# A change to a kernel

A Trainium2 kernel in raw Bass. Each change is traced through the code before it is run; then its result is given, and at the end why.

## The inputs

From the reference program:

~~~python
kernel_name = 'mk_adj_resnorm_d1_adj_512_e4be7f'
_drawn_inputs = setup_inputs
def setup_inputs(seed: int = 0):
    np.random.seed(seed)
    _w = jnp.asarray
    def _rec_inputs():
        import jax
        import jax.numpy as jnp
        _gk = jax.random.key(seed)
        x = 7.22e-05 + 1 * jax.random.normal(jax.random.fold_in(_gk, 1), (16, 1024, 512), jnp.float32)
        _a = jax.random.bernoulli(jax.random.fold_in(_gk, 2), 0.015625, (1024, 1024))
        _a = jnp.logical_or(_a, jnp.swapaxes(_a, -1, -2))
        _a = jnp.logical_or(_a, jnp.eye(1024, dtype=bool))
        _af = _a.astype(jnp.float32)
        adj = _af
        return x, adj
    x, adj = _rec_inputs()
    def _L0_gnn_setup():
        import jax, jax.numpy as jnp
        import numpy as np
        B, N, D = (8, 2048, 512)
        key = jax.random.key(seed)
        k1, k2, k3, k4, k5 = jax.random.split(key, 5)
        neuron_states = jax.random.normal(k1, (B, N, D), dtype=jnp.float32)
        adjacency = jax.random.randint(k2, (N, N), 0, 2).astype(jnp.float32)
        scale = 1.0 / np.sqrt(D)
        Wq = jax.random.normal(k3, (D, D), dtype=jnp.float32) * scale
        Wk = jax.random.normal(k4, (D, D), dtype=jnp.float32) * scale
        Wv = jax.random.normal(k5, (D, D), dtype=jnp.float32) * scale
        return {'neuron_states': neuron_states, 'adjacency': adjacency, 'Wq': Wq, 'Wk': Wk, 'Wv': Wv}
    _L0_gnn_all = _L0_gnn_setup()
    _L0_gnn_in = {k: v for k, v in _L0_gnn_all.items() if k in ('Wq', 'Wk', 'Wv', )}
    del _L0_gnn_all
    return {
        "x": x,
        "adj": adj,
        "L0_gnn_Wq": _L0_gnn_in["Wq"],
        "L0_gnn_Wk": _L0_gnn_in["Wk"],
        "L0_gnn_Wv": _L0_gnn_in["Wv"],
    }
def setup_inputs(seed=0):
    import zlib
    import numpy as np
    out = dict(_drawn_inputs(seed))
    spreads = {}
    factors = {}
    for name, (base, spread) in spreads.items():
        noise = np.random.default_rng([zlib.crc32(name.encode()), seed]).standard_normal(out[name].shape)
        drawn = base * np.exp(spread * noise) if base else spread * noise
        out[name] = jnp.asarray(drawn.astype(out[name].dtype))
    for name, factor in factors.items():
        out[name] = (out[name] * factor).astype(out[name].dtype)
    return out
~~~

## The kernel

This version passes the check below. Parts that the changes do not touch are left out, as marked.

~~~python
from contextlib import ExitStack
import concourse.bass as bass
from concourse import mybir
F32 = mybir.dt.float32
F32R = mybir.dt.float32r
ALU = mybir.AluOpType
ACT = mybir.ActivationFunctionType
AX = mybir.AxisListType
P = 128
BANK = 512
DMA = 16
EPS = 1e-5
X11, X12, X22, S1, S2, S3, S4 = range(7)
B11, B21, B22, T1, T2, T3, T4 = range(7)
LEFT = {1: X11, 2: X12, 3: S4, 4: X22, 5: S1, 6: S2, 7: S3}
RIGHT = {1: B11, 2: B21, 3: B22, 4: T4, 5: T1, 6: T2, 7: T3}
Y_ROUNDS = (1, 5, 2, 6, 4, 7, 3)
S_ROUNDS = (1, 6, 2, 7, 5, 4, 3)
V_ROUNDS = (1, 6, 2, 7, 5, 4, 3)
X_PIECES = (X22, X11, X12, S1, S3, S2, S4)
X_SUMS = (S1, S3, S2, S4)
def adjacency_attention_layernorm(nc, x, xT, adj, wq, wk, wvT, a_kept, w_kept, out):
    B, N, D = x.shape
    KD = D // P
    MT = N // P
    HALVES = N // BANK
    Q = 32
    HT = MT // 2
    assert D == BANK and HALVES == 2 and KD == 4 and MT == 8
    Y_COUNT = 14
    S_COUNT = 28
    V_COUNT = 14
    WSLOTS = 4
    COPIES = (P // Q) ** 2
    SQRING = 2
    CRING = 3
    RRING = 4
    with ExitStack() as ctx:
        def sb(name, shape, dt):
            return ctx.enter_context(nc.sbuf_tensor(name, shape, dt))
        def sem(name):
            return ctx.enter_context(nc.semaphore(name))
# ... lines 43 to 46 left out
        rel = sb("rel", [P, MT, N], F32)
        scr = sb("scr", [P, 6, N], F32)
# ... lines 49 to 52 left out
        block_sums = sb("block_sums", [P, N // Q], F32)
        quad_sums = sb("quad_sums", [P, MT, P // Q], F32)
# ... lines 55 to 61 left out
        banks = ctx.enter_context(nc.psum_tensor("banks", [P, 8, BANK], F32))
        bank = [banks[:, i, :] for i in range(8)]
        wqk_loaded = [sem(f"wqk_loaded{k}") for k in range(KD)]
        wv_loaded = sem("wv_loaded")
        x_loaded = [sem(f"x_loaded{n}") for n in range(2)]
# ... lines 67 to 70 left out
        w_stored = [sem(f"w_stored{i}") for i in range(WSLOTS)]
        a_loaded = sem("a_loaded")
        w_loaded = sem("w_loaded")
        const_set = sem("const_set")
        w_hi_made = sem("w_hi_made")
        w_split = sem("w_split")
        wv_sum = sem("wv_sum")
        wv_hi_made = sem("wv_hi_made")
        wv_split = sem("wv_split")
# ... lines 80 to 82 left out
        a_split = sem("a_split")
        x_hi_made = sem("x_hi_made")
        x_split = sem("x_split")
        x_sum = sem("x_sum")
        y_done = sem("y_done")
        y_p1 = sem("y_p1")
        y_w = sem("y_w")
        y_q = sem("y_q")
# ... lines 91 to 98 left out
        s_done = sem("s_done")
        s_p1 = sem("s_p1")
# ... lines 101 to 125 left out
        blocks_summed = sem("blocks_summed")
        quads_placed = sem("quads_placed")
# ... lines 128 to 144 left out
        adj_slot = {0: 0, 1: 1, 4: 2, 5: 3, 2: 4, 3: 5, 6: 0, 7: 1}
        x_raw = scr[:, 0:4, :]
        def raw_block(n, d):
            return x_raw[:, 2 * d:2 * d + 2, n * BANK:(n + 1) * BANK]
        x21_raw = raw_block(1, 0)
        raw_of = {X11: raw_block(0, 0), X12: raw_block(0, 1), X22: raw_block(1, 1)}
        raw_of.update({S1: raw_of[X22], S3: x21_raw, S2: raw_of[X11], S4: raw_of[X12]})
        x_place = {q: i + 1 for i, q in enumerate(X_PIECES)}
        x_sum_place = {q: i + 1 for i, q in enumerate(X_SUMS)}
        def c11(i):
            return rel[:, i, 0:BANK]
        def c12(i):
            return rel[:, i, BANK:N]
        def c21(i):
            return rel[:, HT + i, 0:BANK]
# ... lines 160 to 177 left out
        V_BLOCKS = ((0, 0), (1, 1), (1, 0), (0, 1))
# ... lines 179 to 184 left out
        def v_count(b, k, i):
            return b * V_COUNT + (2 * V_ROUNDS.index(k) + i + 1)
# ... lines 187 to 195 left out
        ADDED = len(added_order)
        SQUARES = len(square_order)
# ... lines 198 to 201 left out
        w_stage = rel[:, :, :].rearrange("p m (a n) -> p (m a) n", n=BANK)
        wq_raw, wk_raw, a_sums = (w_stage[:, KD * i:KD * (i + 1), :] for i in (0, 2, 3))
        def staged(first):
            return yv[:, first * BANK:(first + KD) * BANK].rearrange("p (i n) -> p i n", n=BANK)
        wq_hi, wq_lo, wk_hi, wk_lo = (staged(first) for first in (0, 8, 12, 22))
        wv_raw = res
        def wv_block(d, e):
            return wv_raw[:, 2 * d:2 * d + 2, e * 2 * P:(e + 1) * 2 * P]
        def wv_sum_block(i):
            return w_stage[:, 8 + 2 * i, :].rearrange("p (d e) -> p d e", d=2)
        wv_raw_of = {B11: wv_block(0, 0), B21: wv_block(1, 0), B22: wv_block(1, 1),
                     T1: wv_sum_block(0), T2: wv_sum_block(1), T3: wv_block(0, 1), T4: wv_block(1, 0)}
        WV_PIECES = (B11, B21, B22, T1, T3, T2, T4)
        WV_SUMS = (T1, T3, T2, T4)
        wv_slot = [squares[:, :, :], square_sum[:, :, :], v_raw[:, 0:2, :], v_raw[:, 2:4, :]]
        w_kept_v = w_kept.rearrange("p (h q n) -> p q h n", h=2, n=BANK)
        def wv_part(i, h):
            return wv_slot[i % WSLOTS][:, h, :].rearrange("p (d e) -> p d e", d=2)
        def w_v(w):
            return w.rearrange("(k p) d -> p k d", p=P)
        A_BANK = 4
        def a_block(d, e):
            return banks[:, A_BANK + 2 * d:A_BANK + 2 * d + 2, e * 2 * P:(e + 1) * 2 * P]
        def a_sum_block(i):
# ... lines 226 to 229 left out
        A_PIECES = (B11, T1, B21, T2, T4, T3, B22)
        A_SUMS = (T1, T3, T2, T4)
        A_HI = (B11, B21, B22, T1, T2, T4, T3)
# ... lines 233 to 235 left out
        def cols(i):
            return slice(i * P, (i + 1) * P)
        block = ctx.enter_context(nc.Block())
        @block.sync
        def _(sp):
            def load_adj(m):
                sp.dma_start(scr[:, adj_slot[m], :], adj_v[:, m, :]).then_inc(adj_loaded[m], DMA)
            def load_x(b):
                for n in (1, 0):
                    rows = slice(n * BANK, (n + 1) * BANK)
                    sp.dma_start(x_raw[:, :, rows], xT_v[b, :, :, rows]).then_inc(x_loaded[n], DMA)
            def load_res(b, t):
                sp.dma_start(res[:, t % RRING, :], x_v[b, :, t, :]).then_inc(res_loaded[t % RRING], DMA)
            for k in range(KD):
                sp.dma_start(wq_raw[:, k, :], w_v(wq)[:, k, :]).then_inc(wqk_loaded[k], DMA)
                sp.dma_start(wk_raw[:, k, :], w_v(wk)[:, k, :]).then_inc(wqk_loaded[k], DMA)
            load_x(0)
            for h in range(2):
                sp.dma_start(wv_raw[:, 2 * h:2 * h + 2, :], w_v(wvT)[:, 2 * h:2 * h + 2, :]).then_inc(wv_loaded, DMA)
            load_adj(2)
            load_adj(3)
            def store_wv(i):
                sp.wait_ge(wv_split, i + 1)
                sp.dma_start(w_kept_v[:, WV_PIECES[i], :, :], wv_slot[i % WSLOTS]).then_inc(w_stored[i % WSLOTS], DMA)
            for i in range(3):
                store_wv(i)
            def store(b, t):
                sp.wait_ge(normed, b * MT + (t + 1))
                sp.dma_start(out_v[b, :, t, :], res[:, t % RRING, :]).then_inc(out_stored[t % RRING], DMA)
            def wait_stored(b, t):
                sp.wait_ge(out_stored[t % RRING], b * (2 * DMA) + (t // RRING + 1) * DMA)
            def batch(b, first, last):
                sp.wait_ge(x_split, b * 7 + 7)
                for m in (0, 1, 4, 5):
                    load_adj(m)
                if first:
                    sp.wait_ge(a_split, 7)
                    sp.dma_start(a_kept, aw[:, :].bitcast(F32)).then_inc(a_stored, DMA)
                    for i in range(3, 7):
                        store_wv(i)
                    for t in range(RRING):
                        load_res(0, t)
                    for i in range(WSLOTS):
                        sp.wait_ge(w_stored[i], 2 * DMA if i < 3 else DMA)
                    sp.wait_ge(a_stored, DMA)
                sp.wait_ge(y_done, b * Y_COUNT + Y_COUNT)
                sp.dma_start(aw[:, :].bitcast(F32), w_kept).then_inc(w_loaded, DMA)
                sp.wait_ge(s_m12, b * HT + 1)
                load_adj(6)
                sp.wait_ge(s_m12, b * HT + 2)
                load_adj(7)
                if not last:
                    sp.wait_ge(s_m21, b * HT + HT)
                    sp.wait_ge(s_m22, b * HT + HT)
                    load_x(b + 1)
                    sp.wait_ge(s_m12, b * HT + HT)
                    load_adj(2)
                    load_adj(3)
                    sp.wait_ge(v_done, b * V_COUNT + V_COUNT)
                    sp.dma_start(aw[:, :].bitcast(F32), a_kept).then_inc(a_loaded, DMA)
                for t in range(MT):
                    store(b, t)
                    if t > 0:
                        wait_stored(b, t - 1)
                        if t - 1 < RRING:
                            load_res(b, t - 1 + RRING)
                        elif not last:
                            load_res(b + 1, t - 1 - RRING)
                wait_stored(b, MT - 1)
                if not last:
                    load_res(b + 1, MT - 1 - RRING)
# ... lines 307 to 311 left out
        def _(pe):
            def product(bank_ap, pairs, first, ready=None):
                on = not first
                for i, ((l_hi, l_lo), (r_hi, r_lo)) in enumerate(pairs):
# ... lines 316 to 318 left out
                    pe.matmul(bank_ap, l_hi, r_lo, start=False, stop=False, skip_group_check=on)
                    mm = pe.matmul(bank_ap, l_lo, r_hi, start=False, stop=i == len(pairs) - 1, skip_group_check=on)
                return mm
            for k in range(KD):
                pe.wait_ge(w_split, 2 * k + 2)
                for j in range(KD):
                    l_hi, l_lo = wq_hi[:, k, cols(j)], wq_lo[:, k, cols(j)]
# ... lines 326 to 331 left out
            def y_products(b):
                pe.wait_ge(a_loaded, b * DMA + DMA)
                for k in Y_ROUNDS:
                    left, right = LEFT[k], RIGHT[k]
                    pe.wait_ge(x_split, b * 7 + x_place[left])
                    pe.wait_ge(a_split, a_place[right])
                    if k == 6:
                        pe.wait_ge(a_sum, a_sum_place[T3])
                    for j in range(2):
                        if k == 1:
# ... lines 342 to 417 left out
            def outputs(b):
                v_order = (4, 5, 6, 7, 0, 1, 2, 3)
                for t in range(MT):
# ... lines 421 to 427 left out
                    product(bank[t],
                            [((chunk_hi[c][:, m, :], chunk_lo[c][:, m, :]), (v_hi[:, m, :], v_lo[:, m, :]))
                             for m in v_order], True, ready).then_inc(o_done, 1)
            def batch(b):
                y_products(b)
                s_products(b, 0)
                s_products(b, 1)
                v_products(b)
                outputs(b)
            with pe.Fori(0, B) as b:
                batch(b)
        @block.scalar
        def _(act):
            def x_piece(b, q):
                if q == X22:
                    act.wait_ge(x_loaded[1], b * DMA + DMA)
                elif q in (X11, X12):
                    act.wait_ge(x_loaded[0], b * DMA + DMA)
                else:
                    act.wait_ge(x_sum, b * 4 + x_sum_place[q])
                act.activation(x_hi[:, q, :, :], raw_of[q], ACT.Copy).then_inc(x_hi_made, 1)
            for k in range(KD):
                act.wait_ge(wqk_loaded[k], 2 * DMA)
                act.activation(wq_hi[:, k, :], wq_raw[:, k, :], ACT.Copy).then_inc(w_hi_made, 1)
                act.activation(wk_hi[:, k, :], wk_raw[:, k, :], ACT.Copy).then_inc(w_hi_made, 1)
            for q in (X22, X11, X12):
                x_piece(0, q)
            def wv_hi_piece(i):
                q = WV_PIECES[i]
                if q in WV_SUMS:
                    act.wait_ge(wv_sum, WV_SUMS.index(q) + 1)
                else:
                    act.wait_ge(wv_loaded, 2 * DMA)
                if i >= WSLOTS:
                    act.wait_ge(w_stored[i - WSLOTS], DMA)
                act.activation(wv_part(i, 0).bitcast(F32R), wv_raw_of[q], ACT.Copy).then_inc(wv_hi_made, 1)
            def a_hi_piece(q):
                if q in A_SUMS:
                    act.wait_ge(a_sum, a_sum_place[q])
                else:
                    act.wait_ge(a_done, 2 if q == B11 else KD)
                act.activation(a_hi[:, q, :, :], a_raw_of[q], ACT.Copy).then_inc(a_hi_made, 1)
            x_piece(0, S1)
            for i in range(3):
                wv_hi_piece(i)
            act.wait_ge(a_done, 2)
            act.activation(a12_raw, a_block(0, 1), ACT.Copy)
            for q in (B11, B21, B22, T1):
                a_hi_piece(q)
            x_piece(0, S3)
            a_hi_piece(T2)
            def y_hi_piece(b, q, j, source):
                act.activation(y_hi[:, q, j, :], source, ACT.Copy).then_inc(y_hi_made[q], 1)
            def y_first(b):
                for j in range(2):
                    act.wait_ge(y_done, y_count(b, 1, j))
                    act.activation(y_p1_raw[j], y_bank["a"][j], ACT.Copy).then_inc(y_p1, 1)
            def y_blocks(b, first):
                for j in range(2):
                    act.wait_ge(y_done, y_count(b, 2, j))
                    act.activation(y_c11_raw[j], y_bank["a"][j], ACT.Copy).then_inc(y_c11, 1)
                    y_hi_piece(b, B11, j, y_bank["a"][j])
                if first:
                    for i in range(3, 7):
                        wv_hi_piece(i)
                for j in range(2):
                    act.wait_ge(y_done, y_count(b, 4, j))
                    y_hi_piece(b, T3, j, y_bank["b"][j])
                for j in range(2):
                    act.wait_ge(y_t2, b * 2 + (j + 1))
                    y_hi_piece(b, T2, j, y_t2_raw[j])
                for j in range(2):
                    act.wait_ge(y_c22, b * 2 + (j + 1))
                    y_hi_piece(b, B22, j, y_b22_raw[j])
                for j in range(2):
                    act.wait_ge(y_c12, b * 2 + (j + 1))
                    y_hi_piece(b, B21, j, y_b21_raw[j])
            def y_t1_block(b, j):
                act.wait_ge(y_t1, b * 2 + (j + 1))
                y_hi_piece(b, T1, j, y_t1_raw[j])
            def y_last_block(b):
                for j in range(2):
                    act.wait_ge(y_t4, b * 2 + (j + 1))
                    y_hi_piece(b, T4, j, y_t4_raw[j])
            def s_copy(b, i):
                act.wait_ge(s_done, s_count(b, 1, i))
                act.activation(c21(i), s_bank[i // 2]["a"][i % 2], ACT.Copy).then_inc(s_p1, 1)
            def square(b, name, i):
                act.wait_ge(masked_sem[name], b * HT + (i + 1))
# ... lines 517 to 524 left out
            def chunk(b, t):
                if t < CRING:
                    act.wait_ge(s_done, b * S_COUNT + S_COUNT)
                    for masked in (s_m11, s_m22, s_m21, s_m12):
                        act.wait_ge(masked, b * HT + HT)
                else:
                    act.wait_ge(o_done, b * MT + (t - CRING + 1))
                act.activation(chunk_hi[t % CRING], rel[:, :, cols(t)], ACT.Copy).then_inc(chunk_hi_made, 1)
            def v_copy(b, i):
                act.wait_ge(v_done, v_count(b, 1, i))
                act.activation(v_p1_raw[i], v_bank["a"][i], ACT.Copy).then_inc(v_p1, 1)
            def v_hi_piece(b, block, i):
                if block == (0, 0):
                    act.wait_ge(v_done, v_count(b, 2, i))
                    source = v_bank["a"][i]
                if block == (1, 1):
                    act.wait_ge(v_c22, b * 2 + (i + 1))
                    source = v_c22_raw[i]
                if block == (1, 0):
                    act.wait_ge(v_c21, b * 2 + (i + 1))
                    source = v_p1_raw[i]
                if block == (0, 1):
                    act.wait_ge(v_c12, b * 2 + (i + 1))
                    source = v_u2_raw[i]
                act.activation(v_block(v_hi, *block, i), pair_of(source), ACT.Copy).then_inc(v_hi_made, 1)
            def batch(b, first, last):
                if not first:
                    y_first(b)
                y_blocks(b, first)
                if first:
                    for i in range(WSLOTS):
                        act.wait_ge(w_stored[i], 2 * DMA if i < 3 else DMA)
                s_copy(b, 0)
                y_t1_block(b, 0)
                s_copy(b, 1)
                y_t1_block(b, 1)
                y_last_block(b)
                for name, i in square_order[0:6]:
                    square(b, name, i)
                s_copy(b, 2)
                s_copy(b, 3)
                for name, i in square_order[6:SQUARES - 1]:
                    square(b, name, i)
                v_copy(b, 0)
                square(b, *square_order[SQUARES - 1])
                v_copy(b, 1)
                chunk(b, 0)
                v_hi_piece(b, (0, 0), 0)
                chunk(b, 1)
                v_hi_piece(b, (0, 0), 1)
                chunk(b, 2)
                for block in V_BLOCKS[1:]:
                    for i in range(2):
                        v_hi_piece(b, block, i)
                for t in range(MT):
                    if not last:
                        for q in {0: (X22,), 1: (X11, X12), 2: (S1,), 3: (S3,), 4: (S2,), 5: (S4,)}.get(t, ()):
                            x_piece(b + 1, q)
                    if t + CRING < MT:
                        chunk(b, t + CRING)
            y_first(0)
            x_piece(0, S2)
            for q in (T4, T3):
                a_hi_piece(q)
            x_piece(0, S4)
            batch(0, True, False)
            with act.Fori(1, B - 1) as b:
                batch(b, False, False)
            batch(B - 1, False, True)
        @block.vector
        def _(dve):
            def x_piece(b, q):
                dve.wait_ge(x_hi_made, b * 7 + x_place[q])
                dve.tensor_tensor(x_lo[:, q, :, :], raw_of[q], x_hi[:, q, :, :].bitcast(F32),
                                  ALU.subtract).then_inc(x_split, 1)
            for k in range(KD):
                dve.wait_ge(w_hi_made, 2 * k + 1)
                dve.tensor_tensor(wq_lo[:, k, :], wq_raw[:, k, :], wq_hi[:, k, :].bitcast(F32),
                                  ALU.subtract).then_inc(w_split, 1)
                dve.wait_ge(w_hi_made, 2 * k + 2)
                dve.tensor_tensor(wk_lo[:, k, :], wk_raw[:, k, :], wk_hi[:, k, :].bitcast(F32),
                                  ALU.subtract).then_inc(w_split, 1)
            for q in (X22, X11, X12):
                x_piece(0, q)
            def a_sum_of(q):
                if q == T1:
                    dve.wait_ge(a_hi_made, a_hi_place[B11])
                    dve.tensor_tensor(a_raw_of[T1], a12_raw, a_block(0, 0), ALU.subtract).then_inc(a_sum, 1)
                if q == T3:
                    dve.wait_ge(a_hi_made, a_hi_place[B22])
                    dve.tensor_tensor(a_raw_of[T3], a_block(1, 1), a12_raw, ALU.subtract).then_inc(a_sum, 1)
                if q == T2:
                    dve.wait_ge(a_sum, a_sum_place[T1])
                    dve.tensor_tensor(a_raw_of[T2], a_block(1, 1), a_raw_of[T1], ALU.subtract).then_inc(a_sum, 1)
                if q == T4:
                    dve.wait_ge(a_sum, a_sum_place[T2])
                    dve.tensor_tensor(a_raw_of[T4], a_raw_of[T2], a_block(1, 0), ALU.subtract).then_inc(a_sum, 1)
            def a_lo_piece(q):
                dve.wait_ge(a_hi_made, a_hi_place[q])
                dve.tensor_tensor(a_lo[:, q, :, :], a_raw_of[q], a_hi[:, q, :, :].bitcast(F32),
                                  ALU.subtract).then_inc(a_split, 1)
            x_piece(0, S1)
            a_sum_of(T1)
            a_lo_piece(B11)
            a_sum_of(T3)
            a_lo_piece(T1)
            a_sum_of(T2)
            a_lo_piece(B21)
            a_sum_of(T4)
            a_lo_piece(T2)
            x_piece(0, S3)
            x_piece(0, S2)
            def y_lo_piece(b, q, j, source):
                dve.wait_ge(y_hi_made[q], b * 2 + (j + 1))
                dve.tensor_tensor(y_lo[:, q, j, :], source, y_hi[:, q, j, :].bitcast(F32),
                                  ALU.subtract).then_inc(y_split[q], 1)
            def y_first(b):
                bb = y_bank["b"]
                for j in range(2):
                    dve.wait_ge(y_p1, b * 2 + (j + 1))
                    dve.wait_ge(y_done, y_count(b, 5, j))
                    dve.tensor_tensor(y_b22_raw[j], bb[j], y_p1_raw[j], ALU.add).then_inc(y_w, 1)
            def y_blocks(b, first):
                a, bb, c = y_bank["a"], y_bank["b"], y_bank["c"]
                for j in range(2):
                    y_lo_piece(b, B11, j, a[j])
                if first:
                    dve.wait_ge(a_split, 7)
                for j in range(2):
                    dve.wait_ge(y_w, b * 2 + (j + 1))
                    dve.wait_ge(y_done, y_count(b, 6, j))
                    dve.tensor_tensor(y_b21_raw[j], c[j], y_b22_raw[j], ALU.add).then_inc(y_q, 1)
                for j in range(2):
                    dve.wait_ge(y_c11, b * 2 + (j + 1))
                    dve.wait_ge(y_hi_made[T3], b * 2 + (j + 1))
                    dve.tensor_tensor(y_t2_raw[j], bb[j], y_c11_raw[j], ALU.add).then_inc(y_t2, 1)
                    y_lo_piece(b, T3, j, bb[j])
                for j in range(2):
                    y_lo_piece(b, T2, j, y_t2_raw[j])
                for j in range(2):
                    dve.wait_ge(y_done, y_count(b, 7, j))
                    dve.tensor_tensor(y_b22_raw[j], c[j], y_b22_raw[j], ALU.add).then_inc(y_c22, 1)
                for j in range(2):
                    dve.wait_ge(y_q, b * 2 + (j + 1))
                    dve.wait_ge(y_done, y_count(b, 3, j))
                    dve.tensor_tensor(y_b21_raw[j], a[j], y_b21_raw[j], ALU.add).then_inc(y_c12, 1)
                for j in range(2):
                    y_lo_piece(b, B21, j, y_b21_raw[j])
# ... lines 673 to 710 left out
            def v_lo_piece(b, block, i, source):
                dve.wait_ge(v_hi_made, b * 8 + (2 * V_BLOCKS.index(block) + i + 1))
                dve.tensor_tensor(v_block(v_lo, *block, i), pair_of(source), v_block(v_hi, *block, i).bitcast(F32),
                                  ALU.subtract).then_inc(v_split, 1)
            def v_sum(b, k, i):
                a, bb, c = (v_bank[n][i] for n in ("a", "b", "c"))
                if k == 6:
                    dve.wait_ge(v_p1, b * 2 + (i + 1))
                    dve.wait_ge(v_done, v_count(b, 6, i))
                    dve.tensor_tensor(v_u2_raw[i], c, v_p1_raw[i], ALU.add).then_inc(v_u2, 1)
                if k == 7:
                    dve.wait_ge(blocks_turned, b * HALVES + (HALVES + HALVES))
                    dve.wait_ge(v_done, v_count(b, 7, i))
                    dve.tensor_tensor(v_c22_raw[i], c, v_p1_raw[i], ALU.add).then_inc(v_r, 1)
                if k == 5:
                    dve.wait_ge(v_r, b * 2 + (i + 1))
                    dve.wait_ge(v_done, v_count(b, 5, i))
                    dve.tensor_tensor(v_c22_raw[i], bb, v_c22_raw[i], ALU.add).then_inc(v_c22, 1)
                if k == 4:
                    dve.wait_ge(v_done, v_count(b, 4, i))
                    dve.tensor_tensor(v_p1_raw[i], c, v_p1_raw[i], ALU.add).then_inc(v_c21, 1)
                if k == 3:
                    dve.wait_ge(v_u2, b * 2 + (i + 1))
                    dve.wait_ge(v_done, v_count(b, 3, i))
                    dve.tensor_tensor(v_u2_raw[i], bb, v_u2_raw[i], ALU.add).then_inc(v_c12, 1)
            def chunk(b, t):
                dve.wait_ge(chunk_hi_made, b * MT + (t + 1))
                dve.tensor_tensor(chunk_lo[t % CRING], rel[:, :, cols(t)], chunk_hi[t % CRING].bitcast(F32),
                                  ALU.subtract).then_inc(chunk_split, 1)
            def turn_squares(b):
                dve.wait_ge(square_added, b * ADDED + (ADDED + SQRING))
                for h in range(HALVES):
                    dve.transpose(squares[:, h, :], square_sum[:, h, :]).then_inc(blocks_turned, 1)
            def norms(b):
                dve.wait_ge(blocks_turned, b * HALVES + (HALVES + HALVES))
                dve.tensor_reduce(block_sums[:, :], squares[:, :, :].rearrange("p h (c q) -> p (h c) q", q=Q),
                                  AX.X, ALU.add).then_inc(blocks_summed, 1)
                dve.wait_ge(blocks_summed, b + 1)
                for to in range(P // Q):
                    for of in range(P // Q):
                        dve.tensor_copy(quad_sums[Q * to:Q * (to + 1), :, of],
                                        block_sums[Q * of:Q * (of + 1), to::P // Q]).then_inc(quads_placed, 1)
                dve.wait_ge(quads_placed, b * COPIES + COPIES)
                dve.tensor_reduce(norm2[:, :], quad_sums[:, :, :], AX.X, ALU.add).then_inc(norm2_made, 1)
            def output(b, t):
                slot = t % RRING
                dve.wait_ge(res_loaded[slot], b * (2 * DMA) + (t // RRING + 1) * DMA)
                dve.wait_ge(rnorm_made, b + 1)
                dve.wait_ge(o_done, b * MT + (t + 1))
                dve.scalar_tensor_tensor(out=res[:, slot, :], in0=bank[t], scalar=rnorm[:, t:t + 1],
                                         in1=res[:, slot, :], op0=ALU.mult, op1=ALU.add).then_inc(o_taken, 1)
                dve.wait_ge(o_taken, b * MT + (t + 1 + MT))
                dve.bn_stats(stats[:, :], res[:, slot, :])
                dve.drain()
                dve.bn_aggr(mean_var[:, :], stats[:, :]).then_inc(mean_var_made, 1)
                dve.wait_ge(mean_var_made, b * MT + (t + 1))
                dve.tensor_scalar(var_eps[:, :], mean_var[:, 1:2], EPS, None, ALU.add).then_inc(var_made, 1)
            def normalise(b, t):
                slot = t % RRING
                dve.wait_ge(rstd_made, b * MT + (t + 1))
                dve.tensor_scalar(res[:, slot, :], res[:, slot, :], mean_var[:, 0:1], rstd[:, 0:1],
                                  ALU.subtract, ALU.mult).then_inc(normed, 1)
            def batch(b, first, last):
                if not first:
                    y_first(b)
                y_blocks(b, first)
                s_blocks(b, 0)
                s_blocks(b, 1)
                v_sum(b, 6, 0)
                v_sum(b, 6, 1)
                chunk(b, 0)
                v_lo_piece(b, (0, 0), 0, v_bank["a"][0])
                v_lo_piece(b, (0, 0), 1, v_bank["a"][1])
                turn_squares(b)
                v_sum(b, 7, 0)
                v_sum(b, 7, 1)
                v_sum(b, 5, 0)
                chunk(b, 1)
                v_sum(b, 5, 1)
                for i in range(2):
                    v_lo_piece(b, (1, 1), i, v_c22_raw[i])
                for i in range(2):
                    v_sum(b, 4, i)
                for i in range(2):
                    v_lo_piece(b, (1, 0), i, v_p1_raw[i])
                for i in range(2):
                    v_sum(b, 3, i)
                for i in range(2):
                    v_lo_piece(b, (0, 1), i, v_u2_raw[i])
                chunk(b, 2)
                norms(b)
                for t in range(MT):
                    if not last:
                        for q in {0: (X22,), 1: (X11, X12), 2: (S1,), 3: (S3,), 4: (S2,), 5: (S4,)}.get(t, ()):
                            x_piece(b + 1, q)
                    output(b, t)
                    if t + CRING < MT:
                        chunk(b, t + CRING)
                    normalise(b, t)
            y_first(0)
            for q in (T4, T3, B22):
                a_lo_piece(q)
            x_piece(0, S4)
            batch(0, True, False)
            with dve.Fori(1, B - 1) as b:
                batch(b, False, False)
            batch(B - 1, False, True)
        @block.gpsimd
        def _(pool):
            pool.memset(minus_half[:, :], -0.5).then_inc(const_set, 1)
            pool.sem_inc(o_taken, MT)
            pool.sem_inc(square_added, SQRING)
            pool.sem_inc(blocks_turned, HALVES)
            pool.sem_inc(a_loaded, DMA)
            pool.wait_ge(const_set, 1)
            def x_sum_of(b, q):
                if q == S1:
                    pool.wait_ge(x_split, b * 7 + x_place[X22])
                    pool.tensor_tensor(raw_of[S1], x21_raw, raw_of[X22], ALU.add).then_inc(x_sum, 1)
                if q == S3:
                    pool.wait_ge(x_sum, b * 4 + x_sum_place[S1])
                    pool.wait_ge(x_loaded[0], b * DMA + DMA)
                    pool.tensor_tensor(raw_of[S3], raw_of[X11], x21_raw, ALU.subtract).then_inc(x_sum, 1)
                if q == S2:
                    pool.wait_ge(x_split, b * 7 + x_place[X11])
                    pool.wait_ge(x_sum, b * 4 + x_sum_place[S3])
                    pool.tensor_tensor(raw_of[S2], raw_of[S1], raw_of[X11], ALU.subtract).then_inc(x_sum, 1)
                if q == S4:
                    pool.wait_ge(x_split, b * 7 + x_place[X12])
                    pool.wait_ge(x_sum, b * 4 + x_sum_place[S2])
                    pool.tensor_tensor(raw_of[S4], raw_of[X12], raw_of[S2], ALU.subtract).then_inc(x_sum, 1)
            for q in X_SUMS:
                x_sum_of(0, q)
            def wv_lo_piece(i):
                pool.wait_ge(wv_hi_made, i + 1)
                pool.tensor_tensor(wv_part(i, 1).bitcast(F32R), wv_raw_of[WV_PIECES[i]], wv_part(i, 0),
                                   ALU.subtract).then_inc(wv_split, 1)
            for i in range(3):
                wv_lo_piece(i)
            pool.tensor_tensor(wv_raw_of[T1], wv_block(0, 1), wv_block(0, 0), ALU.subtract).then_inc(wv_sum, 1)
            pool.wait_ge(wv_sum, 1)
            pool.tensor_tensor(wv_raw_of[T3], wv_block(1, 1), wv_block(0, 1), ALU.subtract).then_inc(wv_sum, 1)
            pool.tensor_tensor(wv_raw_of[T2], wv_block(1, 1), wv_raw_of[T1], ALU.subtract).then_inc(wv_sum, 1)
            pool.wait_ge(wv_sum, 3)
            pool.wait_ge(wv_split, 2)
            pool.tensor_tensor(wv_raw_of[T4], wv_block(1, 0), wv_raw_of[T2], ALU.subtract).then_inc(wv_sum, 1)
            for i in range(3, 7):
                wv_lo_piece(i)
# ... lines 859 to 865 left out
            def y_lo_piece(b, q, j, source):
                pool.wait_ge(y_hi_made[q], b * 2 + (j + 1))
                pool.tensor_tensor(y_lo[:, q, j, :], source, y_hi[:, q, j, :].bitcast(F32),
                                   ALU.subtract).then_inc(y_split[q], 1)
            def y_blocks(b):
                t1_raw(b, 0)
                t1_raw(b, 1)
                y_lo_piece(b, T1, 0, y_t1_raw[0])
                t4_raw(b, 0)
                y_lo_piece(b, T1, 1, y_t1_raw[1])
                t4_raw(b, 1)
                y_lo_piece(b, T4, 0, y_t4_raw[0])
                y_lo_piece(b, T4, 1, y_t4_raw[1])
# ... lines 879 to 882 left out
            def add_square(b, name, i):
# ... lines 884 to 887 left out
                pool.tensor_tensor(square_sum[:, h, :], square_sum[:, h, :], squares[:, n % SQRING, :],
                                   ALU.add).then_inc(square_added, 1)
            def s_blocks(b):
                for name, i in square_order:
                    if name == "m22" and i % 2 == 0:
                        mask22(b, i)
                        mask22(b, i + 1)
                    if (name, i) not in firsts:
                        add_square(b, name, i)
            def power_norm(b):
                pool.wait_ge(norm2_made, b + 1)
                pool.tensor_tensor(rnorm[:, :], norm2[:, :], minus_half[:, :], ALU.pow).then_inc(rnorm_made, 1)
            def power_var(b, t):
                pool.wait_ge(var_made, b * MT + (t + 1))
                pool.tensor_tensor(rstd[:, :], var_eps[:, :], minus_half[:, 0:1], ALU.pow).then_inc(rstd_made, 1)
            def batch(b, last):
                y_blocks(b)
                s_blocks(b)
                power_norm(b)
                if not last:
                    x_sum_of(b + 1, S1)
                    x_sum_of(b + 1, S3)
                power_var(b, 0)
                if not last:
                    x_sum_of(b + 1, S2)
                power_var(b, 1)
                if not last:
                    x_sum_of(b + 1, S4)
                for t in range(2, MT):
                    power_var(b, t)
            with pool.Fori(0, B - 1) as b:
                batch(b, False)
            batch(B - 1, True)
def kernel(x, adj, L0_gnn_Wq, L0_gnn_Wk, L0_gnn_Wv):
# ... lines 922 to 934 left out
    args = [nc.dram_tensor(name, a.shape, mybir.dt.from_np(a.dtype), kind="ExternalInput").ap()
            for name, a in arrays.items()]
    a_kept = nc.dram_tensor("a_kept", (P, 14 * BANK), F32).ap()
    w_kept = nc.dram_tensor("w_kept", (P, 14 * BANK), F32).ap()
    out = nc.dram_tensor("out", x.shape, mybir.dt.from_np(x.dtype), kind="ExternalOutput").ap()
# ... lines 940 to 943 left out
~~~

## The check

Each version is built for the chip and then run in the instruction-level simulator with its race detector on. The run must end, and the outputs must be finite and agree with the reference within bounds. A version can fail by a data race, a semaphore race, a deadlock, NaN or inf, wrong values, a read of memory that it has not written, or a refusal by the build. The simulator fills memory that was never written with NaN and refuses most reads of bytes that still belong to an earlier tile. The race detector takes semaphore waits and drains, with what follows from them, as order. Queue order serves between TensorE's matmuls and transposes, except in the row-tile case below; on another engine it does not order a compute instruction's write after an earlier compute instruction's read, whatever the distance. It also counts as data races, when nothing orders them, two engines on one PSUM bank and 32-partition quadrant, reads included; two matmuls from different row tiles of one tiling mode into one bank and quadrant; and two Pool instructions in which different Q7 cores both read or both write the same 16 partitions, the cores being counted from each operand's start partition. A wait on an engine's compute instruction covers its earlier compute instructions. Most reads of SBUF or PSUM bytes last written under another tensor's name are refused, padding included.

## Change 1, to the kernel above

~~~diff
--- before.py
+++ after.py
@@ -2,6 +2,7 @@
 import concourse.bass as bass
 from concourse import mybir
 F32 = mybir.dt.float32
+BF16 = mybir.dt.bfloat16
 F32R = mybir.dt.float32r
 ALU = mybir.AluOpType
 ACT = mybir.ActivationFunctionType
@@ -17,7 +18,7 @@
 Y_ROUNDS = (1, 5, 2, 6, 4, 7, 3)
 S_ROUNDS = (1, 6, 2, 7, 5, 4, 3)
 V_ROUNDS = (1, 6, 2, 7, 5, 4, 3)
-X_PIECES = (X22, X11, X12, S1, S3, S2, S4)
+X_PIECES = (X22, X11, S1, X12, S3, S2, S4)
 X_SUMS = (S1, S3, S2, S4)
 def adjacency_attention_layernorm(nc, x, xT, adj, wq, wk, wvT, a_kept, w_kept, out):
     B, N, D = x.shape
@@ -31,6 +32,7 @@
     S_COUNT = 28
     V_COUNT = 14
     WSLOTS = 4
+    IDLE_PRODUCTS = 11
     COPIES = (P // Q) ** 2
     SQRING = 2
     CRING = 3
@@ -72,6 +74,7 @@
         a_loaded = sem("a_loaded")
         w_loaded = sem("w_loaded")
         const_set = sem("const_set")
+        zeros_set = sem("zeros_set")
         w_hi_made = sem("w_hi_made")
         w_split = sem("w_split")
         wv_sum = sem("wv_sum")
@@ -84,6 +87,7 @@
         x_hi_made = sem("x_hi_made")
         x_split = sem("x_split")
         x_sum = sem("x_sum")
+        first_sum = {q: sem(f"first_sum{q}") for q in (S1, S2, S3, S4)}
         y_done = sem("y_done")
         y_p1 = sem("y_p1")
         y_w = sem("y_w")
@@ -148,9 +152,10 @@
             return x_raw[:, 2 * d:2 * d + 2, n * BANK:(n + 1) * BANK]
         x21_raw = raw_block(1, 0)
         raw_of = {X11: raw_block(0, 0), X12: raw_block(0, 1), X22: raw_block(1, 1)}
-        raw_of.update({S1: raw_of[X22], S3: x21_raw, S2: raw_of[X11], S4: raw_of[X12]})
+        raw_of.update({S1: raw_of[X22], S3: x21_raw, S2: raw_of[X22], S4: raw_of[X12]})
         x_place = {q: i + 1 for i, q in enumerate(X_PIECES)}
         x_sum_place = {q: i + 1 for i, q in enumerate(X_SUMS)}
+        X_IN_TILE = {0: (X22, X11), 1: (S1,), 2: (X12,), 3: (S3,), 4: (S2,), 5: (S4,)}
         def c11(i):
             return rel[:, i, 0:BANK]
         def c12(i):
@@ -219,6 +224,7 @@
             return wv_slot[i % WSLOTS][:, h, :].rearrange("p (d e) -> p d e", d=2)
         def w_v(w):
             return w.rearrange("(k p) d -> p k d", p=P)
+        zeros = w_stage[:, KD, :].bitcast(BF16)
         A_BANK = 4
         def a_block(d, e):
             return banks[:, A_BANK + 2 * d:A_BANK + 2 * d + 2, e * 2 * P:(e + 1) * 2 * P]
@@ -257,8 +263,6 @@
             def store_wv(i):
                 sp.wait_ge(wv_split, i + 1)
                 sp.dma_start(w_kept_v[:, WV_PIECES[i], :, :], wv_slot[i % WSLOTS]).then_inc(w_stored[i % WSLOTS], DMA)
-            for i in range(3):
-                store_wv(i)
             def store(b, t):
                 sp.wait_ge(normed, b * MT + (t + 1))
                 sp.dma_start(out_v[b, :, t, :], res[:, t % RRING, :]).then_inc(out_stored[t % RRING], DMA)
@@ -269,10 +273,10 @@
                 for m in (0, 1, 4, 5):
                     load_adj(m)
                 if first:
+                    for i in range(7):
+                        store_wv(i)
                     sp.wait_ge(a_split, 7)
                     sp.dma_start(a_kept, aw[:, :].bitcast(F32)).then_inc(a_stored, DMA)
-                    for i in range(3, 7):
-                        store_wv(i)
                     for t in range(RRING):
                         load_res(0, t)
                     for i in range(WSLOTS):
@@ -319,6 +323,9 @@
                     pe.matmul(bank_ap, l_hi, r_lo, start=False, stop=False, skip_group_check=on)
                     mm = pe.matmul(bank_ap, l_lo, r_hi, start=False, stop=i == len(pairs) - 1, skip_group_check=on)
                 return mm
+            pe.wait_ge(zeros_set, 1)
+            for i in range(IDLE_PRODUCTS):
+                pe.matmul(bank[0], zeros[:, 0:P], zeros[:, 0:BANK], start=True, stop=True)
             for k in range(KD):
                 pe.wait_ge(w_split, 2 * k + 2)
                 for j in range(KD):
@@ -438,11 +445,13 @@
                 batch(b)
         @block.scalar
         def _(act):
-            def x_piece(b, q):
+            def x_piece(b, q, first=False):
                 if q == X22:
                     act.wait_ge(x_loaded[1], b * DMA + DMA)
                 elif q in (X11, X12):
                     act.wait_ge(x_loaded[0], b * DMA + DMA)
+                elif first:
+                    act.wait_ge(first_sum[q], 1)
                 else:
                     act.wait_ge(x_sum, b * 4 + x_sum_place[q])
                 act.activation(x_hi[:, q, :, :], raw_of[q], ACT.Copy).then_inc(x_hi_made, 1)
@@ -450,8 +459,6 @@
                 act.wait_ge(wqk_loaded[k], 2 * DMA)
                 act.activation(wq_hi[:, k, :], wq_raw[:, k, :], ACT.Copy).then_inc(w_hi_made, 1)
                 act.activation(wk_hi[:, k, :], wk_raw[:, k, :], ACT.Copy).then_inc(w_hi_made, 1)
-            for q in (X22, X11, X12):
-                x_piece(0, q)
             def wv_hi_piece(i):
                 q = WV_PIECES[i]
                 if q in WV_SUMS:
@@ -467,14 +474,13 @@
                 else:
                     act.wait_ge(a_done, 2 if q == B11 else KD)
                 act.activation(a_hi[:, q, :, :], a_raw_of[q], ACT.Copy).then_inc(a_hi_made, 1)
-            x_piece(0, S1)
-            for i in range(3):
-                wv_hi_piece(i)
+            for q in (X22, X11, S1):
+                x_piece(0, q, True)
             act.wait_ge(a_done, 2)
             act.activation(a12_raw, a_block(0, 1), ACT.Copy)
             for q in (B11, B21, B22, T1):
                 a_hi_piece(q)
-            x_piece(0, S3)
+            x_piece(0, X12, True)
             a_hi_piece(T2)
             def y_hi_piece(b, q, j, source):
                 act.activation(y_hi[:, q, j, :], source, ACT.Copy).then_inc(y_hi_made[q], 1)
@@ -530,6 +536,12 @@
                 else:
                     act.wait_ge(o_done, b * MT + (t - CRING + 1))
                 act.activation(chunk_hi[t % CRING], rel[:, :, cols(t)], ACT.Copy).then_inc(chunk_hi_made, 1)
+            def place_quads(b):
+                act.wait_ge(blocks_summed, b + 1)
+                for to in range(P // Q):
+                    for of in range(P // Q):
+                        act.activation(quad_sums[Q * to:Q * (to + 1), :, of], block_sums[Q * of:Q * (of + 1), to::P // Q],
+                                       ACT.Copy).then_inc(quads_placed, 1)
             def v_copy(b, i):
                 act.wait_ge(v_done, v_count(b, 1, i))
                 act.activation(v_p1_raw[i], v_bank["a"][i], ACT.Copy).then_inc(v_p1, 1)
@@ -551,14 +563,14 @@
                 if not first:
                     y_first(b)
                 y_blocks(b, first)
-                if first:
-                    for i in range(WSLOTS):
-                        act.wait_ge(w_stored[i], 2 * DMA if i < 3 else DMA)
                 s_copy(b, 0)
                 y_t1_block(b, 0)
                 s_copy(b, 1)
                 y_t1_block(b, 1)
                 y_last_block(b)
+                if first:
+                    for i in range(WSLOTS):
+                        act.wait_ge(w_stored[i], 2 * DMA if i < 3 else DMA)
                 for name, i in square_order[0:6]:
                     square(b, name, i)
                 s_copy(b, 2)
@@ -573,20 +585,27 @@
                 chunk(b, 1)
                 v_hi_piece(b, (0, 0), 1)
                 chunk(b, 2)
+                place_quads(b)
                 for block in V_BLOCKS[1:]:
                     for i in range(2):
                         v_hi_piece(b, block, i)
+                if not last:
+                    for q in X_IN_TILE[0]:
+                        x_piece(b + 1, q)
                 for t in range(MT):
-                    if not last:
-                        for q in {0: (X22,), 1: (X11, X12), 2: (S1,), 3: (S3,), 4: (S2,), 5: (S4,)}.get(t, ()):
-                            x_piece(b + 1, q)
                     if t + CRING < MT:
                         chunk(b, t + CRING)
+                    if not last:
+                        for q in X_IN_TILE.get(t + 1, ()):
+                            x_piece(b + 1, q)
             y_first(0)
-            x_piece(0, S2)
+            x_piece(0, S3, True)
+            x_piece(0, S2, True)
             for q in (T4, T3):
                 a_hi_piece(q)
-            x_piece(0, S4)
+            x_piece(0, S4, True)
+            for i in range(3):
+                wv_hi_piece(i)
             batch(0, True, False)
             with act.Fori(1, B - 1) as b:
                 batch(b, False, False)
@@ -604,8 +623,13 @@
                 dve.wait_ge(w_hi_made, 2 * k + 2)
                 dve.tensor_tensor(wk_lo[:, k, :], wk_raw[:, k, :], wk_hi[:, k, :].bitcast(F32),
                                   ALU.subtract).then_inc(w_split, 1)
-            for q in (X22, X11, X12):
-                x_piece(0, q)
+            def x_first_sum(q):
+                if q == S1:
+                    dve.wait_ge(x_split, x_place[X22])
+                    dve.tensor_tensor(raw_of[S1], x21_raw, raw_of[X22], ALU.add).then_inc(first_sum[S1], 1)
+                if q == S2:
+                    dve.wait_ge(x_split, x_place[S1])
+                    dve.tensor_tensor(raw_of[S2], raw_of[S1], raw_of[X11], ALU.subtract).then_inc(first_sum[S2], 1)
             def a_sum_of(q):
                 if q == T1:
                     dve.wait_ge(a_hi_made, a_hi_place[B11])
@@ -623,17 +647,22 @@
                 dve.wait_ge(a_hi_made, a_hi_place[q])
                 dve.tensor_tensor(a_lo[:, q, :, :], a_raw_of[q], a_hi[:, q, :, :].bitcast(F32),
                                   ALU.subtract).then_inc(a_split, 1)
+            x_piece(0, X22)
+            x_first_sum(S1)
+            x_piece(0, X11)
             x_piece(0, S1)
             a_sum_of(T1)
             a_lo_piece(B11)
+            a_lo_piece(T1)
             a_sum_of(T3)
-            a_lo_piece(T1)
             a_sum_of(T2)
             a_lo_piece(B21)
-            a_sum_of(T4)
+            x_piece(0, X12)
+            x_first_sum(S2)
             a_lo_piece(T2)
             x_piece(0, S3)
             x_piece(0, S2)
+            a_sum_of(T4)
             def y_lo_piece(b, q, j, source):
                 dve.wait_ge(y_hi_made[q], b * 2 + (j + 1))
                 dve.tensor_tensor(y_lo[:, q, j, :], source, y_hi[:, q, j, :].bitcast(F32),
@@ -741,15 +770,11 @@
                 dve.wait_ge(square_added, b * ADDED + (ADDED + SQRING))
                 for h in range(HALVES):
                     dve.transpose(squares[:, h, :], square_sum[:, h, :]).then_inc(blocks_turned, 1)
-            def norms(b):
+            def sum_squares(b):
                 dve.wait_ge(blocks_turned, b * HALVES + (HALVES + HALVES))
                 dve.tensor_reduce(block_sums[:, :], squares[:, :, :].rearrange("p h (c q) -> p (h c) q", q=Q),
                                   AX.X, ALU.add).then_inc(blocks_summed, 1)
-                dve.wait_ge(blocks_summed, b + 1)
-                for to in range(P // Q):
-                    for of in range(P // Q):
-                        dve.tensor_copy(quad_sums[Q * to:Q * (to + 1), :, of],
-                                        block_sums[Q * of:Q * (of + 1), to::P // Q]).then_inc(quads_placed, 1)
+            def norms(b):
                 dve.wait_ge(quads_placed, b * COPIES + COPIES)
                 dve.tensor_reduce(norm2[:, :], quad_sums[:, :, :], AX.X, ALU.add).then_inc(norm2_made, 1)
             def output(b, t):
@@ -782,6 +807,7 @@
                 v_lo_piece(b, (0, 0), 0, v_bank["a"][0])
                 v_lo_piece(b, (0, 0), 1, v_bank["a"][1])
                 turn_squares(b)
+                sum_squares(b)
                 v_sum(b, 7, 0)
                 v_sum(b, 7, 1)
                 v_sum(b, 5, 0)
@@ -789,6 +815,7 @@
                 v_sum(b, 5, 1)
                 for i in range(2):
                     v_lo_piece(b, (1, 1), i, v_c22_raw[i])
+                norms(b)
                 for i in range(2):
                     v_sum(b, 4, i)
                 for i in range(2):
@@ -798,18 +825,21 @@
                 for i in range(2):
                     v_lo_piece(b, (0, 1), i, v_u2_raw[i])
                 chunk(b, 2)
-                norms(b)
                 for t in range(MT):
-                    if not last:
-                        for q in {0: (X22,), 1: (X11, X12), 2: (S1,), 3: (S3,), 4: (S2,), 5: (S4,)}.get(t, ()):
+                    if t == 0 and not last:
+                        for q in X_IN_TILE[0]:
                             x_piece(b + 1, q)
                     output(b, t)
                     if t + CRING < MT:
                         chunk(b, t + CRING)
+                    if not last:
+                        for q in X_IN_TILE.get(t + 1, ()):
+                            x_piece(b + 1, q)
                     normalise(b, t)
             y_first(0)
-            for q in (T4, T3, B22):
+            for q in (T4, T3):
                 a_lo_piece(q)
+            a_lo_piece(B22)
             x_piece(0, S4)
             batch(0, True, False)
             with dve.Fori(1, B - 1) as b:
@@ -817,11 +847,13 @@
             batch(B - 1, False, True)
         @block.gpsimd
         def _(pool):
+            pool.memset(w_stage[:, KD, :], 0.0).then_inc(zeros_set, 1)
             pool.memset(minus_half[:, :], -0.5).then_inc(const_set, 1)
             pool.sem_inc(o_taken, MT)
             pool.sem_inc(square_added, SQRING)
             pool.sem_inc(blocks_turned, HALVES)
             pool.sem_inc(a_loaded, DMA)
+            pool.sem_inc(x_sum, 4)
             pool.wait_ge(const_set, 1)
             def x_sum_of(b, q):
                 if q == S1:
@@ -832,15 +864,19 @@
                     pool.wait_ge(x_loaded[0], b * DMA + DMA)
                     pool.tensor_tensor(raw_of[S3], raw_of[X11], x21_raw, ALU.subtract).then_inc(x_sum, 1)
                 if q == S2:
-                    pool.wait_ge(x_split, b * 7 + x_place[X11])
-                    pool.wait_ge(x_sum, b * 4 + x_sum_place[S3])
+                    pool.wait_ge(x_split, b * 7 + x_place[S1])
                     pool.tensor_tensor(raw_of[S2], raw_of[S1], raw_of[X11], ALU.subtract).then_inc(x_sum, 1)
                 if q == S4:
                     pool.wait_ge(x_split, b * 7 + x_place[X12])
                     pool.wait_ge(x_sum, b * 4 + x_sum_place[S2])
                     pool.tensor_tensor(raw_of[S4], raw_of[X12], raw_of[S2], ALU.subtract).then_inc(x_sum, 1)
-            for q in X_SUMS:
-                x_sum_of(0, q)
+            pool.wait_ge(first_sum[S1], 1)
+            pool.wait_ge(x_loaded[0], DMA)
+            pool.wait_ge(a_split, 1)
+            pool.tensor_tensor(raw_of[S3], raw_of[X11], x21_raw, ALU.subtract).then_inc(first_sum[S3], 1)
+            pool.wait_ge(first_sum[S2], 1)
+            pool.wait_ge(x_split, x_place[X12])
+            pool.tensor_tensor(raw_of[S4], raw_of[X12], raw_of[S2], ALU.subtract).then_inc(first_sum[S4], 1)
             def wv_lo_piece(i):
                 pool.wait_ge(wv_hi_made, i + 1)
                 pool.tensor_tensor(wv_part(i, 1).bitcast(F32R), wv_raw_of[WV_PIECES[i]], wv_part(i, 0),
@@ -904,17 +940,13 @@
                 y_blocks(b)
                 s_blocks(b)
                 power_norm(b)
-                if not last:
-                    x_sum_of(b + 1, S1)
-                    x_sum_of(b + 1, S3)
-                power_var(b, 0)
-                if not last:
-                    x_sum_of(b + 1, S2)
-                power_var(b, 1)
-                if not last:
-                    x_sum_of(b + 1, S4)
-                for t in range(2, MT):
+                sums = {} if last else {-1: (S1,), 0: (S3,), 1: (S2,), 2: (S4,)}
+                for q in sums.get(-1, ()):
+                    x_sum_of(b + 1, q)
+                for t in range(MT):
                     power_var(b, t)
+                    for q in sums.get(t, ()):
+                        x_sum_of(b + 1, q)
             with pool.Fori(0, B - 1) as b:
                 batch(b, False)
             batch(B - 1, True)
~~~

### Trace

1. Hunks in order.
- `BF16`, `IDLE_PRODUCTS = 11`, semaphores `zeros_set` and `first_sum` (four) are added.
- `X_PIECES` becomes X22, X11, S1, X12, S3, S2, S4; `raw_of[S2]` moves from X11's bytes to X22's; `X_IN_TILE` is added.
- `zeros` is row `KD` of `w_stage` (in `rel`) seen as bf16.
- SP: `store_wv(0..2)` moves into `batch`, ahead of the `a_split` wait.
- PE: 11 products of `zeros` into `bank[0]`.
- ACT: first-batch x pieces wait on `first_sum`; `wv_hi_piece(0..2)` move later; `place_quads` is new; the `w_stored` waits move behind `s_copy(b, 0)`, `s_copy(b, 1)` and the y tails.
- DVE: S1 and S2 of batch 0 are summed here; a-sums reordered; `norms` split and moved earlier.
- Pool: memset of zeros, `x_sum` preset to 4, S3 and S4 of batch 0 on `first_sum`, sums spread over the tiles.

2. Zeros. Pool writes all 512 fp32 of `w_stage[:, 4, :]`, then increments `zeros_set`; PE waits for 1 before reading 128 and 512 of the 1024 bf16 values. bf16 SBUF operands and a 512-column fp32 output fit one bank. Rows 0..3 are `wq_raw`, 8..11 `wk_raw`, 12..15 `a_sums`, so no load shares row 4. `bank[0]` is rewritten by later PE work, which queue order serves. The location of `a12_raw` is left out; if it were row 4, ACT writes it after `a_done` of 2, a later PE increment, and that would cover these reads.

3. Batch 0 x pieces. Places are X22=1, X11=2, S1=3, X12=4, S3=5, S2=6, S4=7. ACT makes the hi parts in that order; DVE the lo parts likewise. S1 overwrites X22 after `x_split` 1, when both readers have finished. S2 overwrites S1 after `x_split` 3, which follows ACT's third hi part and DVE's third lo part. S3 overwrites x21 on Pool after `first_sum[S1]`, the only reader of x21. S4 overwrites X12 after `x_split` 4 and `first_sum[S2]`. X11 is never overwritten until the adjacency loads, which wait for `x_split` 7. No race here.

4. Does Pool's `wait_ge(a_split, 1)` close a cycle? `a_split` 1 is DVE's `a_lo_piece(B11)`, after X22, X11 and S1 only; none needs S3. ACT reaches `a_hi_piece(B11)` without S3 as well. No cycle.

5. A pieces. DVE's lo order is B11, T1, B21, T2, T4, T3, B22, equal to `A_PIECES`; sums go T1, T3, T2, T4, equal to `A_SUMS`. ACT's hi order stays B11, B21, B22, T1, T2, T4, T3. T1's lo needs hi count 4, which needs only `a_sum` 1, already issued. T4's sum is later, reading banks 6 and 7; `y_bank` is left out, so its overlap cannot be settled from the printed lines.

6. Later batches. `x_sum` starts at 4, so batch 1 reads 5 to 8. Pool makes S1 after `power_norm`, S3 after variance 0, S2 after 1, S4 after 2. DVE takes S1 in t=0, X12 in t=1, S3 in t=2, S2 in t=3, S4 in t=4, each before `normalise(b, t)`. S3 for t=2 needs only variance 0. S2 waits for `x_split` place 3, from t=0. The last batch makes no sums. The counts meet.

7. Norms. DVE increments `blocks_summed`, ACT waits for b+1 and makes 16 copies of 32 partitions, DVE waits for 16(b+1). DVE's next rewrite of `block_sums` follows that wait, and ACT's next rewrite of `quad_sums` follows DVE's next `blocks_summed`, later in DVE's queue than the reduce, whose own completion such a wait covers. ACT reaches `place_quads` before the (1,1) hi parts, and DVE does `sum_squares` before needing them. This closes.

8. SP. `store_wv(0)` now follows `x_split` 7. ACT makes S4's hi part and wv pieces 0..2 before `batch`; piece 4 waits for `w_stored[0]` at 16, which SP can issue. Pieces 3..6 of ACT come after `y_c11` and do not need `a_kept` stored. No cycle.

9. The moved `w_stored` waits. Which writes did they guard? The squares and the v slots, still behind them at `square`. But `s_copy(b, 0)` now runs before them: `act.activation(c21(i), s_bank[...]` with `c21(0) = rel[:, HT + 0, 0:BANK]`, that is `rel[:, 4, 0:512]`. As `w_stage` rows are 2m+a, this is row 8. `wv_sum_block(0)` is `w_stage[:, 8 + 0, :]`, the raw T1 of wv. The bytes are identical.

10. Who still reads row 8? Pool: T2's sum, and `wv_lo_piece(3)`, since `WV_PIECES[3]` is T1. Before the change, `w_stored[3] >= 16` came ahead of the copy; SP issues that store after `wv_split` 4, so Pool's lo piece 3 had finished. Is there another path now? Going back through ACT: pieces 4, 5, 6 wait for `w_stored[0..2]` at 16, which prove `wv_split` 3 only. Piece 6 waits for `wv_sum` 4, T4's sum, which Pool issues before `for i in range(3, 7): wv_lo_piece(i)`. The y waits `y_t2`, `y_c22`, `y_c12` come from DVE.

11. Could `s_done` of round 1 carry the order? That product takes B11 of y, whose hi part is ACT's and lo part DVE's. The Y rounds before it need `x_split` 7 and `a_split` 7, hence Pool's S4, which precedes every wv piece on Pool. `s_products` is partly left out; a wait there on Pool's T1 or T4 y pieces would order it, but round 1 uses neither, and the printed DVE lines add no Pool dependency.

12. `s_copy(b, 1)` writes row 10, raw T2 of wv, read by `wv_lo_piece(5)`. It follows `y_t1_block(b, 0)`, which waits for `y_t1`; the printed order puts Pool's `t1_raw` after all wv pieces, and if that is its incrementer the row is covered. Only the first copy, placed ahead of any such wait, stays exposed. The Trainium skill's overview treats engines as independent processors joined through semaphores, so ACT's lateness is not an order.

13. Weighing: the x reordering, the norms split and the counts close. The one fault found is the write-after-read in `rel[:, 4, 0:512]` between ACT's `s_copy(0, 0)` and Pool's `wv_lo_piece(3)`. It is present on every schedule as a missing order, though timing probably leaves the values right. The forecast is a data race; the remaining doubt is an unseen wait in `s_products`.

Verdict before the run: it fails with a data race (chance of passing: 14 in 100).

### Result

The version failed with a data race.

~~~text
RaceCondition: Single-core race (core 0)
WRITE(rel) without proper synchronization with prior op READ(rel) which is Pool instruction #17, but this WRITE is only synchronized with Pool instructions through #16.
Prior Instruction I-3001 :  PL TensorTensor wait:S[wv_hi_made]>=4 out=[dt.float32r@v_raw_set+1536:[[2048, 128], [1, 512]]] in=[dt.float32@rel_set+4096:[[8192, 128], [1, 512]], dt.float32@v_raw_set+1024:[[2048, 128], [1, 512]]] op=AluOpType.subtract  update:S[wv_split]++1
Current Instruction I-1262 : ACT Activation wait:S[s_done]>=1 out=[dt.float32@rel_set+4096:[[8192, 128], [1, 512]]] in=[dt.float32@banks_set+3072:[[4096, 128], [1, 512]], 0, 1, 0] func=ActivationFunctionType.Copy  update:S[s_p1]++1
~~~

## Trying a fix

Steps 9 to 13 hold: I-3001 is Pool's `wv_lo_piece(3)` (#17, `wv_hi_made` 4), and I-1262 is `s_copy(0, 0)`, covered only through #16. `s_copy` needs a wait on `wv_split`; a count of 7 also covers piece 5's row 10 while leaving the moved `w_stored` waits alone.

~~~diff
--- before.py
+++ after.py
@@ -564,4 +564,6 @@
                     y_first(b)
                 y_blocks(b, first)
+                if first:
+                    act.wait_ge(wv_split, 7)
                 s_copy(b, 0)
                 y_t1_block(b, 0)
~~~

`wv_split` 7 follows all Pool reads of rows 8 and 10, and each lo piece waited for its ACT hi piece, so ACT's own reads are covered too. No cycle should arise: ACT issued all hi pieces already, and Pool runs the lo pieces before its y work. The remaining risk is a second race in omitted lines, such as a left-out alias guarded by the moved `w_stored` waits or by the old norms order. Chance of passing: 77 in 100.

The patched version passed the check.

The pass bears out the missing wait; the patched version was not run on a chip. This is a cure: `s_copy(0, 0)` now waits on the Pool reads, and the `w_stored` waits stay moved. It gives up that copy's overlap with Pool's last lo pieces. Counts 4 before the first copy and 6 before `s_copy(b, 1)` would be enough for rows 8 and 10. The try says "Steps 9 to 13 hold", but step 10's list of readers is short by one, and steps 11 and 12 rest partly on left-out lines.

## Why change 1 failed

The rule that decides the case comes from the check's terms and the message: a write needs order, from semaphore waits or drains and what follows from them, after another engine's read of the same bytes. Before the change, the `w_stored` waits ahead of the copy gave that order, since the store of piece 3 is issued only once its lo part is made. The change moves those waits behind the copy, and no other wait ahead of it reaches that lo part.

A chip could be harmed: the Trainium skill's architecture overview calls unsynced concurrent access a real hazard. Whether timing spoils T1's low part is not run.

The trace in hindsight. The forecast was right. Steps 9 and 10 decided it: the row is shared, and ACT's waits reach T4's sum but not the lo piece behind it.

Step 5 is false in "needs only `a_sum` 1": hi count 4 also takes B11, B21 and B22, which wait for `a_done` 2 or KD. Step 6 is false in "needs only variance 0": the S3 sum also waits for `x_sum` of S1 and for `x_loaded[0]`. Neither touches the verdict. Step 10's list of row 8's readers leaves out ACT's own `wv_hi_piece(3)`; ACT's wait on `y_t2`, which DVE makes after `y_hi_made[T3]`, orders that read.

Step 11 guessed the operands of S round 1 with `s_products` left out; the result settles that no wait there ordered this pair. Step 12's cover through `t1_raw` also rested on left-out lines. The patched version no longer depends on it, because ACT's wait for `wv_split` 7 covers row 10 too.

To carry over. When a change moves a block of semaphore waits later on one engine, list every read and write it now passes and map those bytes to all aliases of the buffer. Then check that the remaining order reaches the last reader and writer before each write, and the last writer before each read, not merely the instruction queued just before it.
